# A change to a kernel

A Trainium2 kernel in Tile for eight cores. Each change is traced through the code before it is run; then its result is given, and at the end why.

## The inputs

From the reference program:

~~~python
kernel_name = 'mk_rec_standalone_d1_rec_r8_756f7b'
_drawn_inputs = setup_float32
def setup_float32(seed: int=0):
    np.random.seed(seed)
    _w = jnp.asarray
    def _rec_inputs():
        import jax
        import jax.numpy as jnp
        _rk = jax.random.key(0)
        r_x = -7.10856e-05 + 0.999911 * jax.random.normal(jax.random.fold_in(_rk, 1), (512, 512, 64), jnp.float32)
        return r_x
    r_x = _rec_inputs()
    def _L0_rec_setup():
        import jax, jax.numpy as jnp
        import numpy as np
        B, DIM, C = (256, 512, 64)
        INTER = DIM // 4
        EPS = 1e-05
        key = jax.random.key(0)
        ks = jax.random.split(key, 14)
        def n(k, shape, scale=0.05):
            return jax.random.normal(k, shape, dtype=jnp.float32) * scale
        return {'x': jax.random.normal(ks[0], (B, DIM, C), dtype=jnp.float32), 'W1': n(ks[1], (C, INTER, DIM)), 'b1': n(ks[2], (C, INTER)), 'g1': 1.0 + n(ks[3], (C, INTER)), 'be1': n(ks[4], (C, INTER)), 'm1': n(ks[5], (C, INTER)), 'v1': jax.random.uniform(ks[6], (C, INTER), dtype=jnp.float32, minval=0.5, maxval=1.5), 'W2': n(ks[7], (C, DIM, INTER)), 'b2': n(ks[8], (C, DIM)), 'g2': 1.0 + n(ks[9], (C, DIM)), 'be2': n(ks[10], (C, DIM)), 'm2': n(ks[11], (C, DIM)), 'v2': jax.random.uniform(ks[12], (C, DIM), dtype=jnp.float32, minval=0.5, maxval=1.5)}
    _L0_rec_all = _L0_rec_setup()
    _L0_rec_in = {k: v for k, v in _L0_rec_all.items() if k in ('W1', 'b1', 'g1', 'be1', 'm1', 'v1', 'W2', 'b2', 'g2', 'be2', 'm2', 'v2')}
    del _L0_rec_all
    return {'r_x': r_x, 'L0_rec_W1': _L0_rec_in['W1'], 'L0_rec_b1': _L0_rec_in['b1'], 'L0_rec_g1': _L0_rec_in['g1'], 'L0_rec_be1': _L0_rec_in['be1'], 'L0_rec_m1': _L0_rec_in['m1'], 'L0_rec_v1': _L0_rec_in['v1'], 'L0_rec_W2': _L0_rec_in['W2'], 'L0_rec_b2': _L0_rec_in['b2'], 'L0_rec_g2': _L0_rec_in['g2'], 'L0_rec_be2': _L0_rec_in['be2'], 'L0_rec_m2': _L0_rec_in['m2'], 'L0_rec_v2': _L0_rec_in['v2']}
def setup_float32(seed=0):
    import zlib
    import numpy as np
    out = dict(_drawn_inputs(seed))
    spreads = {}
    factors = {'L0_rec_b1': 5.659,
     'L0_rec_g1': 4.965,
     'L0_rec_be1': 5.899,
     'L0_rec_m1': 5.697,
     'L0_rec_g2': 200.0,
     'L0_rec_be2': 24.268,
     'L0_rec_v2': 21.836}
    for name, (base, spread) in spreads.items():
        noise = np.random.default_rng([zlib.crc32(name.encode()), seed]).standard_normal(out[name].shape)
        drawn = base * np.exp(spread * noise) if base else spread * noise
        out[name] = jnp.asarray(drawn.astype(out[name].dtype))
    for name, factor in factors.items():
        out[name] = (out[name] * factor).astype(out[name].dtype)
    return out
def setup_inputs():
    return {k: jnp.asarray(v).astype(jnp.bfloat16) for k, v in setup_float32(0).items()}
~~~

## The kernel

This version passes the check below.

~~~python
from contextlib import ExitStack
from concourse import bass, mybir
from concourse.kernels.custom_comms.operand import get_peer_info
from concourse.libnrt import ArmIdentity
from concourse.masks import make_identity
BF = mybir.dt.bfloat16
F32 = mybir.dt.float32
ACT = mybir.ActivationFunctionType
ALU = mybir.AluOpType
EPS = 1e-5
AXES = ("core_a", "core_b", "hbm")
def input_shard_spec():
    spec = {"r_x": (None, None, AXES)}
    for n in ("W1", "W2"):
        spec["L0_rec_" + n] = (AXES, None, None)
    for n in ("b1", "g1", "be1", "m1", "v1", "b2", "g2", "be2", "m2", "v2"):
        spec["L0_rec_" + n] = (AXES, None)
    return spec
def kernel(tc, ins, outs):
    nc = tc.nc
    pid = nc.partition_id()
    x = ins["r_x"]
    p = {k[len("L0_rec_"):]: v for k, v in ins.items() if k != "r_x"}
    out = outs[0]
    NC = 8
    NJ = 4
    NQ = 4
    NSLOT = 3
    by_logical = {}
    for k in range(128):
        a = ArmIdentity(k, n=128)
        by_logical[a.logical] = a
    with ExitStack() as es:
        const = es.enter_context(tc.tile_pool(name="const", bufs=1))
        raw = es.enter_context(tc.tile_pool(name="raw", bufs=5))
        work = es.enter_context(tc.tile_pool(name="work", bufs=2))
        ypool = es.enter_context(tc.tile_pool(name="ypool", bufs=3))
        opool = es.enter_context(tc.tile_pool(name="opool", bufs=4))
        tp = es.enter_context(tc.psum_pool(name="tp", bufs=3))
        hp = es.enter_context(tc.psum_pool(name="hp", bufs=2))
        yp = es.enter_context(tc.psum_pool(name="yp", bufs=3))
        recv = [const.tile([128, 7, 128, 8], BF, name=f"recv{s}") for s in range(NSLOT)]
        W1n = raw.tile([128, NC, 512], BF, name="W1n", tag="raw")
        W2n = raw.tile([128, NQ, NC, 128], BF, name="W2n", tag="raw")
        xn = []
        w1v = p["W1"][:, :, :].rearrange("c i d -> i c d")
        nc.sync.dma_start(out=W1n[:, 0:4, :], in_=w1v[:, 0:4, :])
        nc.sync.dma_start(out=W1n[:, 4:8, :], in_=w1v[:, 4:8, :])
        x0 = raw.tile([128, 512, NC], BF, name="x0", tag="raw")
        nc.scalar.dma_start(out=x0[:, 0:256, :], in_=x[0:128, 0:256, :])
        nc.scalar.dma_start(out=x0[:, 256:512, :], in_=x[0:128, 256:512, :])
        prm = const.tile([40, 5, 128], BF, name="prm")
        order = ("v", "g", "b", "m", "be")
        for n, nm in enumerate(order):
            nc.gpsimd.dma_start(
                out=prm[0:32, n, :], in_=p[nm + "2"][:, :].flatten().rearrange("(r e) -> r e", e=128)
            )
            nc.scalar.dma_start(out=prm[32:40, n, :], in_=p[nm + "1"][:, :])
        w2v = p["W2"][:, :, :].rearrange("c (q d) i -> d q c i", d=128)
        for q in range(NQ):
            nc.sync.dma_start(out=W2n[:, q, :, :], in_=w2v[:, q, :, :])
        xn.append(x0)
        for j in range(1, NJ):
            xj = raw.tile([128, 512, NC], BF, name=f"x{j}", tag="raw")
            nc.sync.dma_start(out=xj[:], in_=x[j * 128:(j + 1) * 128, :, :])
            xn.append(xj)
        ident = const.tile([128, 128], BF, name="ident")
        make_identity(nc, ident[:])
        identf = const.tile([128, 128], F32, name="identf")
        nc.vector.tensor_copy(identf[:], ident[:])
        ones = const.tile([2, 128], BF, name="ones")
        nc.vector.memset(ones[:], 1.0)
        st = const.tile([40, 2, 128], F32, name="st")
        tmp = const.tile([40, 128], F32, name="tmpf")
        epsc = const.tile([40, 1], F32, name="epsc")
        nc.vector.memset(epsc[:], EPS)
        nc.scalar.activation(tmp[:], prm[:, 0, :], ACT.Sqrt, bias=epsc[:])
        rs = const.tile([40, 128], F32, name="rs")
        nc.vector.reciprocal(rs[:], tmp[:])
        nc.vector.tensor_tensor(st[:, 0, :], rs[:], prm[:, 1, :], op=ALU.mult)
        nc.vector.tensor_tensor(tmp[:], prm[:, 2, :], prm[:, 3, :], op=ALU.subtract)
        nc.vector.tensor_tensor(tmp[:], tmp[:], st[:, 0, :], op=ALU.mult)
        nc.vector.tensor_tensor(st[:, 1, :], tmp[:], prm[:, 4, :], op=ALU.add)
        hilo = const.tile([32, 2, 128], BF, name="hilo")
        nc.vector.tensor_copy(hilo[:, 0, :], st[0:32, 1, :])
        nc.vector.tensor_tensor(hilo[:, 1, :], st[0:32, 1, :], hilo[:, 0, :], op=ALU.subtract)
        t2 = const.tile([2, NC, 512], BF, name="t2")
        for n in range(2):
            nc.scalar.dma_start(
                out=t2[n:n + 1, :, :].rearrange("o c (q d) -> o (c q) d", d=128), in_=hilo[:, n, :]
            )
        pst = hp.tile([128, 2, 40], F32, name="pst", tag="h")
        for n in range(2):
            nc.tensor.transpose(pst[:, n, :], st[:, n, :], identf[0:40, 0:40])
        stT = const.tile([128, 2, 40], F32, name="stT")
        nc.vector.tensor_copy(stT[:], pst[:])
        W1T = const.tile([128, NC, 4, 128], BF, name="W1T")
        W2T = const.tile([128, NQ, NC, 128], BF, name="W2T")
        W2s = const.tile([128, NQ, NC, 128], BF, name="W2s")
        def w1_pair(c0):
            t = tp.tile([128, 2, 4, 128], BF, name="w1t", tag="tp")
            for c in range(2):
                for k in range(4):
                    nc.tensor.transpose(t[:, c, k, :], W1n[:, c0 + c, k * 128:(k + 1) * 128], ident[:])
            nc.vector.tensor_copy(W1T[:, c0:c0 + 2, :, :], t[:])
        def w2_block(q):
            for c in range(NC):
                s = stT[:, 0, c * 4 + q:c * 4 + q + 1]
                if q == 0:
                    nc.vector.tensor_scalar_mul(W2s[:, q, c, :], W2n[:, q, c, :], s)
                else:
                    nc.scalar.activation(W2s[:, q, c, :], W2n[:, q, c, :], ACT.Copy, scale=s)
            t = tp.tile([128, NC, 128], BF, name="w2t", tag="tp")
            for c in range(NC):
                nc.tensor.transpose(t[:, c, :], W2s[:, q, c, :], ident[:])
            nc.vector.tensor_copy(W2T[:, q, :, :], t[:])
        def x_pair(j, xT, c0):
            t = tp.tile([128, 2, 4, 128], BF, name="xt", tag="tp")
            for c in range(2):
                for k in range(4):
                    nc.tensor.transpose(t[:, c, k, :], xn[j][:, k * 128:(k + 1) * 128, c0 + c], ident[:])
            nc.vector.tensor_copy(xT[:, c0:c0 + 2, :, :], t[:])
        def hidden(xT, hT, c0):
            ph = hp.tile([128, 4, 128], F32, name="ph", tag="h")
            for c in range(4):
                for k in range(4):
                    nc.tensor.matmul(
                        ph[:, c, :], W1T[:, c0 + c, k, :], xT[:, c0 + c, k, :], start=(k == 0), stop=(k == 3)
                    )
            for c in range(4):
                cc = 32 + c0 + c
                nc.scalar.activation(
                    hT[:, c0 + c, :], ph[:, c, :], ACT.Relu,
                    bias=stT[:, 1, cc:cc + 1], scale=stT[:, 0, cc:cc + 1],
                )
        def second(hT, y, q):
            for c0 in (0, 4):
                py = yp.tile([128, 4, 128], F32, name="py", tag="y")
                nc.tensor.matmul(
                    py[:], ones[:], t2[:, c0:c0 + 4, q * 128:(q + 1) * 128], start=True, stop=False
                )
                for c in range(4):
                    nc.tensor.matmul(
                        py[:, c, :], hT[:, c0 + c, :], W2T[:, q, c0 + c, :], start=False, stop=(c == 3)
                    )
                nc.scalar.activation(
                    y[:, q, :, c0:c0 + 4].rearrange("p d c -> p c d"), py[:], ACT.Sigmoid
                )
        ys = {}
        def compute(j):
            xT = work.tile([128, NC, 4, 128], BF, name="xT", tag="xT")
            hT = work.tile([128, NC, 128], BF, name="hT", tag="hT")
            y = ypool.tile([128, NQ, 128, NC], BF, name="y", tag="y")
            ys[j] = y
            for c0 in (0, 4):
                for cc in (c0, c0 + 2):
                    if j == 0:
                        w1_pair(cc)
                    x_pair(j, xT, cc)
                hidden(xT, hT, c0)
            for q in range(NQ):
                if j == 0:
                    w2_block(q)
                second(hT, y, q)
        cc = es.enter_context(
            tc.collective(
                replica_groups=[list(range(8))], shared_outs=[r[:] for r in recv], sems=16 + NSLOT
            )
        )
        got, credits = cc.sems[:16], cc.sems[16:]
        def exchange(k):
            j, q = divmod(k, NQ)
            s = k % NSLOT
            credit = credits[s]
            for arm in tc.SwitchCoreId([mybir.EngineType.Pool], n=128):
                rank = arm.logical % 8
                base = arm.logical - rank
                if rank == 0:
                    if k == 0:
                        cc.wait_entry_barrier(synchronizes=[recv[0][:]])
                    if k >= NSLOT:
                        for r in range(1, 8):
                            to = by_logical[base + r].pa
                            info = get_peer_info(arm.pa, to)
                            cc.remote_sem_update(
                                credit, pid=to.pnc, routing_id=to.rid,
                                dma_engine_mask=info.peer_dma_mask & -info.peer_dma_mask,
                                release=[recv[s][:]],
                            )
                    cc.wait_inc(got[k], inc_total(arm, base), acquire=[recv[s][:]])
                else:
                    if k >= NSLOT:
                        cc.wait_inc(credit, 1, acquire=[recv[s][:]], block_collective=True)
                    to = by_logical[base].pa
                    info = get_peer_info(arm.pa, to)
                    cc.remote_dma(
                        recv[s][:, rank - 1, :, :].rearrange("p d c -> p (d c)"),
                        ys[j][:, q, :, :].rearrange("p d c -> p (d c)"),
                        remote_sem=got[k], pid=to.pnc, routing_id=to.rid,
                        dma_engine_mask=info.peer_dma_mask,
                    )
        def inc_total(arm, base):
            return sum(
                get_peer_info(by_logical[base + r].pa, arm.pa).peer_dma_mask.bit_count() for r in range(1, 8)
            )
        def assemble(k):
            j, q = divmod(k, NQ)
            s = k % NSLOT
            with tc.If(pid == 0):
                for half in range(2):
                    d = slice(half * 64, half * 64 + 64)
                    o = opool.tile([128, 64, 64], BF, name="o", tag="o")
                    nc.vector.tensor_copy(o[:, :, 0:8], ys[j][:, q, d, :])
                    nc.vector.tensor_copy(
                        o[:, :, 8:64].rearrange("p d (r c) -> p r d c", c=8), recv[s][:, :, d, :]
                    )
                    d0 = q * 128 + half * 64
                    nc.sync.dma_start(out=out[j * 128:(j + 1) * 128, d0:d0 + 64, :], in_=o[:])
        compute(0)
        compute(1)
        for k in range(16):
            exchange(k)
            assemble(k)
            if k == 3:
                compute(2)
            if k == 7:
                compute(3)
~~~

## The check

Each version is built for the chip and then run in the instruction-level simulator with its race detector on. The run must end, and the outputs must be finite and agree with the reference within bounds. A version can fail by a data race, a semaphore race, a deadlock, NaN or inf, wrong values, a read of memory that it has not written, or a refusal by the build. The simulator fills memory that was never written with NaN and refuses most reads of bytes that still belong to an earlier tile. Tile gives a tile its slot at its first write; tiles of one tag take their slots in the order in which the code first writes them, while other ready work may be reordered; a deadlock over slots is found when the kernel is built.

## Change 1, to the kernel above

~~~diff
--- before.py
+++ after.py
@@ -18,116 +18,120 @@
     return spec
 def kernel(tc, ins, outs):
     nc = tc.nc
-    pid = nc.partition_id()
+    ET = mybir.EngineType
+    pid = nc.partition_id(engines=[ET.SP, ET.DVE])
     x = ins["r_x"]
     p = {k[len("L0_rec_"):]: v for k, v in ins.items() if k != "r_x"}
     out = outs[0]
     NC = 8
     NJ = 4
     NQ = 4
-    NSLOT = 3
-    by_logical = {}
-    for k in range(128):
-        a = ArmIdentity(k, n=128)
-        by_logical[a.logical] = a
+    NSLOT = 5
+    NCH = NJ * NQ
+    arms = [ArmIdentity(k, n=128) for k in range(128)]
+    by_logical = {a.logical: a for a in arms}
+    def credit_table():
+        rows = []
+        for a in arms:
+            row, used = [], 0
+            if a.logical % 8 == 0:
+                for r in (4, 5, 6, 7, 1, 2, 3):
+                    to = by_logical[a.logical + r]
+                    free = get_peer_info(a.pa, to.pa).peer_dma_mask & ~used
+                    bit = free & -free
+                    used |= bit
+                    row.append((int(to), bit.bit_length() - 1))
+            rows.append(tuple(row))
+        return tuple(rows)
+    table = credit_table()
     with ExitStack() as es:
         const = es.enter_context(tc.tile_pool(name="const", bufs=1))
-        raw = es.enter_context(tc.tile_pool(name="raw", bufs=5))
+        raw = es.enter_context(tc.tile_pool(name="raw", bufs=4))
         work = es.enter_context(tc.tile_pool(name="work", bufs=2))
-        ypool = es.enter_context(tc.tile_pool(name="ypool", bufs=3))
-        opool = es.enter_context(tc.tile_pool(name="opool", bufs=4))
+        ypool = es.enter_context(tc.tile_pool(name="ypool", bufs=5))
+        opool = es.enter_context(tc.tile_pool(name="opool", bufs=3))
         tp = es.enter_context(tc.psum_pool(name="tp", bufs=3))
         hp = es.enter_context(tc.psum_pool(name="hp", bufs=2))
         yp = es.enter_context(tc.psum_pool(name="yp", bufs=3))
         recv = [const.tile([128, 7, 128, 8], BF, name=f"recv{s}") for s in range(NSLOT)]
         W1n = raw.tile([128, NC, 512], BF, name="W1n", tag="raw")
+        xn = [raw.tile([128, 512, NC], BF, name="x0", tag="raw")]
         W2n = raw.tile([128, NQ, NC, 128], BF, name="W2n", tag="raw")
-        xn = []
-        w1v = p["W1"][:, :, :].rearrange("c i d -> i c d")
-        nc.sync.dma_start(out=W1n[:, 0:4, :], in_=w1v[:, 0:4, :])
-        nc.sync.dma_start(out=W1n[:, 4:8, :], in_=w1v[:, 4:8, :])
-        x0 = raw.tile([128, 512, NC], BF, name="x0", tag="raw")
-        nc.scalar.dma_start(out=x0[:, 0:256, :], in_=x[0:128, 0:256, :])
-        nc.scalar.dma_start(out=x0[:, 256:512, :], in_=x[0:128, 256:512, :])
         prm = const.tile([40, 5, 128], BF, name="prm")
-        order = ("v", "g", "b", "m", "be")
-        for n, nm in enumerate(order):
-            nc.gpsimd.dma_start(
-                out=prm[0:32, n, :], in_=p[nm + "2"][:, :].flatten().rearrange("(r e) -> r e", e=128)
-            )
-            nc.scalar.dma_start(out=prm[32:40, n, :], in_=p[nm + "1"][:, :])
-        w2v = p["W2"][:, :, :].rearrange("c (q d) i -> d q c i", d=128)
-        for q in range(NQ):
-            nc.sync.dma_start(out=W2n[:, q, :, :], in_=w2v[:, q, :, :])
-        xn.append(x0)
-        for j in range(1, NJ):
-            xj = raw.tile([128, 512, NC], BF, name=f"x{j}", tag="raw")
-            nc.sync.dma_start(out=xj[:], in_=x[j * 128:(j + 1) * 128, :, :])
-            xn.append(xj)
         ident = const.tile([128, 128], BF, name="ident")
         make_identity(nc, ident[:])
+        w1v = p["W1"][:, :, :].rearrange("c i d -> i c d")
+        w2v = p["W2"][:, :, :].rearrange("c (q d) i -> d q c i", d=128)
+        def load_w1(c0):
+            nc.sync.dma_start(out=W1n[:, c0:c0 + 2, :], in_=w1v[:, c0:c0 + 2, :])
+        def load_w2(q):
+            nc.sync.dma_start(out=W2n[:, q, :, :], in_=w2v[:, q, :, :])
+        with tc.manual_schedule(engines={ET.SP, ET.Activation}):
+            for n, nm in enumerate(("v", "g", "b", "m", "be")):
+                nc.scalar.dma_start(out=prm[32:40, n, :], in_=p[nm + "1"][:, :])
+                nc.gpsimd.dma_start(
+                    out=prm[0:32, n, :], in_=p[nm + "2"][:, :].flatten().rearrange("(r e) -> r e", e=128)
+                )
+            nc.sync.dma_start(out=xn[0][:, 0:256, :], in_=x[0:128, 0:256, :])
+            nc.sync.dma_start(out=xn[0][:, 256:512, :], in_=x[0:128, 256:512, :])
+            load_w1(0)
+            load_w1(2)
+            load_w2(0)
+            load_w1(4)
+            load_w1(6)
+            for q in range(1, NQ):
+                load_w2(q)
         identf = const.tile([128, 128], F32, name="identf")
-        nc.vector.tensor_copy(identf[:], ident[:])
-        ones = const.tile([2, 128], BF, name="ones")
-        nc.vector.memset(ones[:], 1.0)
+        sel = const.tile([32, NQ, 128], BF, name="sel")
+        mask = const.tile([32, NC], BF, name="mask")
+        selc = const.tile([32, NQ], BF, name="selc")
+        epsc = const.tile([40, 1], F32, name="epsc")
         st = const.tile([40, 2, 128], F32, name="st")
+        sq = const.tile([40, 128], F32, name="sq")
         tmp = const.tile([40, 128], F32, name="tmpf")
-        epsc = const.tile([40, 1], F32, name="epsc")
-        nc.vector.memset(epsc[:], EPS)
-        nc.scalar.activation(tmp[:], prm[:, 0, :], ACT.Sqrt, bias=epsc[:])
         rs = const.tile([40, 128], F32, name="rs")
-        nc.vector.reciprocal(rs[:], tmp[:])
-        nc.vector.tensor_tensor(st[:, 0, :], rs[:], prm[:, 1, :], op=ALU.mult)
-        nc.vector.tensor_tensor(tmp[:], prm[:, 2, :], prm[:, 3, :], op=ALU.subtract)
-        nc.vector.tensor_tensor(tmp[:], tmp[:], st[:, 0, :], op=ALU.mult)
-        nc.vector.tensor_tensor(st[:, 1, :], tmp[:], prm[:, 4, :], op=ALU.add)
         hilo = const.tile([32, 2, 128], BF, name="hilo")
-        nc.vector.tensor_copy(hilo[:, 0, :], st[0:32, 1, :])
-        nc.vector.tensor_tensor(hilo[:, 1, :], st[0:32, 1, :], hilo[:, 0, :], op=ALU.subtract)
-        t2 = const.tile([2, NC, 512], BF, name="t2")
-        for n in range(2):
-            nc.scalar.dma_start(
-                out=t2[n:n + 1, :, :].rearrange("o c (q d) -> o (c q) d", d=128), in_=hilo[:, n, :]
-            )
-        pst = hp.tile([128, 2, 40], F32, name="pst", tag="h")
-        for n in range(2):
-            nc.tensor.transpose(pst[:, n, :], st[:, n, :], identf[0:40, 0:40])
+        t2 = const.tile([32, 2, NC, 128], BF, name="t2")
         stT = const.tile([128, 2, 40], F32, name="stT")
-        nc.vector.tensor_copy(stT[:], pst[:])
         W1T = const.tile([128, NC, 4, 128], BF, name="W1T")
         W2T = const.tile([128, NQ, NC, 128], BF, name="W2T")
-        W2s = const.tile([128, NQ, NC, 128], BF, name="W2s")
+        warm = const.tile([128, 512], BF, name="warm")
+        dmy = const.tile([40, 1], F32, name="dmy")
         def w1_pair(c0):
             t = tp.tile([128, 2, 4, 128], BF, name="w1t", tag="tp")
             for c in range(2):
                 for k in range(4):
                     nc.tensor.transpose(t[:, c, k, :], W1n[:, c0 + c, k * 128:(k + 1) * 128], ident[:])
             nc.vector.tensor_copy(W1T[:, c0:c0 + 2, :, :], t[:])
-        def w2_block(q):
+        def w2_scale(q, eng):
             for c in range(NC):
-                s = stT[:, 0, c * 4 + q:c * 4 + q + 1]
-                if q == 0:
-                    nc.vector.tensor_scalar_mul(W2s[:, q, c, :], W2n[:, q, c, :], s)
-                else:
-                    nc.scalar.activation(W2s[:, q, c, :], W2n[:, q, c, :], ACT.Copy, scale=s)
+                s = stT[:, 0, c * NQ + q:c * NQ + q + 1]
+                eng.tensor_scalar_mul(W2n[:, q, c, :], W2n[:, q, c, :], s)
+        def w2_turn(q):
             t = tp.tile([128, NC, 128], BF, name="w2t", tag="tp")
             for c in range(NC):
-                nc.tensor.transpose(t[:, c, :], W2s[:, q, c, :], ident[:])
+                nc.tensor.transpose(t[:, c, :], W2n[:, q, c, :], ident[:])
             nc.vector.tensor_copy(W2T[:, q, :, :], t[:])
-        def x_pair(j, xT, c0):
-            t = tp.tile([128, 2, 4, 128], BF, name="xt", tag="tp")
+        def x_part(j, xT, c0, k0, act=False):
+            t = tp.tile([128, 4, 2, 128], BF, name="xt", tag="tp")
+            for c in range(4):
+                for k in range(2):
+                    d = slice((k0 + k) * 128, (k0 + k + 1) * 128)
+                    nc.tensor.transpose(t[:, c, k, :], xn[j][:, d, c0 + c], ident[:])
+            if act:
+                nc.scalar.copy(xT[:, :, k0:k0 + 2, :], t[:])
+            else:
+                nc.vector.tensor_copy(xT[:, :, k0:k0 + 2, :], t[:])
+        def hidden_mm(xT, c0):
+            ph = hp.tile([128, 2, 128], F32, name="ph", tag="h")
             for c in range(2):
                 for k in range(4):
-                    nc.tensor.transpose(t[:, c, k, :], xn[j][:, k * 128:(k + 1) * 128, c0 + c], ident[:])
-            nc.vector.tensor_copy(xT[:, c0:c0 + 2, :, :], t[:])
-        def hidden(xT, hT, c0):
-            ph = hp.tile([128, 4, 128], F32, name="ph", tag="h")
-            for c in range(4):
-                for k in range(4):
                     nc.tensor.matmul(
-                        ph[:, c, :], W1T[:, c0 + c, k, :], xT[:, c0 + c, k, :], start=(k == 0), stop=(k == 3)
+                        ph[:, c, :], W1T[:, c0 + c, k, :], xT[:, c0 % 4 + c, k, :], start=(k == 0), stop=(k == 3)
                     )
-            for c in range(4):
+            return ph
+        def hidden_act(ph, hT, c0):
+            for c in range(2):
                 cc = 32 + c0 + c
                 nc.scalar.activation(
                     hT[:, c0 + c, :], ph[:, c, :], ACT.Relu,
@@ -136,92 +140,157 @@
         def second(hT, y, q):
             for c0 in (0, 4):
                 py = yp.tile([128, 4, 128], F32, name="py", tag="y")
-                nc.tensor.matmul(
-                    py[:], ones[:], t2[:, c0:c0 + 4, q * 128:(q + 1) * 128], start=True, stop=False
-                )
+                for n in range(2):
+                    nc.tensor.matmul(py[:], sel[:, q, :], t2[:, n, c0:c0 + 4, :], start=(n == 0), stop=False)
                 for c in range(4):
                     nc.tensor.matmul(
                         py[:, c, :], hT[:, c0 + c, :], W2T[:, q, c0 + c, :], start=False, stop=(c == 3)
                     )
-                nc.scalar.activation(
-                    y[:, q, :, c0:c0 + 4].rearrange("p d c -> p c d"), py[:], ACT.Sigmoid
-                )
+                d = slice(q % 2 * 128, q % 2 * 128 + 128)
+                nc.scalar.activation(y[:, d, c0:c0 + 4].rearrange("p d c -> p c d"), py[:], ACT.Sigmoid)
         ys = {}
-        def compute(j):
-            xT = work.tile([128, NC, 4, 128], BF, name="xT", tag="xT")
-            hT = work.tile([128, NC, 128], BF, name="hT", tag="hT")
-            y = ypool.tile([128, NQ, 128, NC], BF, name="y", tag="y")
-            ys[j] = y
-            for c0 in (0, 4):
-                for cc in (c0, c0 + 2):
-                    if j == 0:
-                        w1_pair(cc)
-                    x_pair(j, xT, cc)
-                hidden(xT, hT, c0)
-            for q in range(NQ):
-                if j == 0:
-                    w2_block(q)
-                second(hT, y, q)
+        def new_y(j, h):
+            ys[j, h] = ypool.tile([128, 256, NC], BF, name="y", tag="y")
+            return ys[j, h]
         cc = es.enter_context(
             tc.collective(
-                replica_groups=[list(range(8))], shared_outs=[r[:] for r in recv], sems=16 + NSLOT
+                replica_groups=[list(range(8))], shared_outs=[r[:] for r in recv], sems=NCH + 1 + NSLOT
             )
         )
-        got, credits = cc.sems[:16], cc.sems[16:]
-        def exchange(k):
+        got, credits = cc.sems[:NCH + 1], cc.sems[NCH + 1:]
+        def inc_total(arm, base):
+            return sum(
+                get_peer_info(by_logical[base + r].pa, arm.pa).peer_dma_mask.bit_count() for r in range(1, 8)
+            )
+        def send(k, d0, nd, sem):
             j, q = divmod(k, NQ)
             s = k % NSLOT
-            credit = credits[s]
-            for arm in tc.SwitchCoreId([mybir.EngineType.Pool], n=128):
+            for arm in tc.SwitchCoreId([ET.Pool], n=128):
                 rank = arm.logical % 8
                 base = arm.logical - rank
                 if rank == 0:
-                    if k == 0:
+                    if k == 0 and d0 == 0:
                         cc.wait_entry_barrier(synchronizes=[recv[0][:]])
                     if k >= NSLOT:
-                        for r in range(1, 8):
-                            to = by_logical[base + r].pa
-                            info = get_peer_info(arm.pa, to)
-                            cc.remote_sem_update(
-                                credit, pid=to.pnc, routing_id=to.rid,
-                                dma_engine_mask=info.peer_dma_mask & -info.peer_dma_mask,
-                                release=[recv[s][:]],
-                            )
-                    cc.wait_inc(got[k], inc_total(arm, base), acquire=[recv[s][:]])
+                        cc.wait_inc(credits[s], 1, block_collective=True)
+                    cc.wait_inc(sem, inc_total(arm, base), acquire=[recv[s][:, :, d0:d0 + nd, :]])
                 else:
                     if k >= NSLOT:
-                        cc.wait_inc(credit, 1, acquire=[recv[s][:]], block_collective=True)
+                        cc.wait_inc(credits[s], 1, acquire=[recv[s][:]], block_collective=True)
                     to = by_logical[base].pa
                     info = get_peer_info(arm.pa, to)
+                    dy = q % 2 * 128 + d0
                     cc.remote_dma(
-                        recv[s][:, rank - 1, :, :].rearrange("p d c -> p (d c)"),
-                        ys[j][:, q, :, :].rearrange("p d c -> p (d c)"),
-                        remote_sem=got[k], pid=to.pnc, routing_id=to.rid,
+                        recv[s][:, rank - 1, d0:d0 + nd, :].rearrange("p d c -> p (d c)"),
+                        ys[j, q // 2][:, dy:dy + nd, :].rearrange("p d c -> p (d c)"),
+                        remote_sem=sem, pid=to.pnc, routing_id=to.rid,
                         dma_engine_mask=info.peer_dma_mask,
                     )
-        def inc_total(arm, base):
-            return sum(
-                get_peer_info(by_logical[base + r].pa, arm.pa).peer_dma_mask.bit_count() for r in range(1, 8)
-            )
-        def assemble(k):
+        def assemble(k, half):
             j, q = divmod(k, NQ)
             s = k % NSLOT
             with tc.If(pid == 0):
-                for half in range(2):
-                    d = slice(half * 64, half * 64 + 64)
-                    o = opool.tile([128, 64, 64], BF, name="o", tag="o")
-                    nc.vector.tensor_copy(o[:, :, 0:8], ys[j][:, q, d, :])
-                    nc.vector.tensor_copy(
-                        o[:, :, 8:64].rearrange("p d (r c) -> p r d c", c=8), recv[s][:, :, d, :]
-                    )
-                    d0 = q * 128 + half * 64
-                    nc.sync.dma_start(out=out[j * 128:(j + 1) * 128, d0:d0 + 64, :], in_=o[:])
-        compute(0)
-        compute(1)
-        for k in range(16):
-            exchange(k)
-            assemble(k)
+                d = slice(half * 64, half * 64 + 64)
+                dy = q % 2 * 128 + half * 64
+                o = opool.tile([128, 64, 64], BF, name="o", tag="o")
+                nc.vector.tensor_copy(o[:, :, 0:8], ys[j, q // 2][:, dy:dy + 64, :])
+                nc.vector.tensor_copy(
+                    o[:, :, 8:64].rearrange("p d (r c) -> p r d c", c=8), recv[s][:, :, d, :]
+                )
+                d0 = q * 128 + half * 64
+                nc.sync.dma_start(out=out[j * 128:(j + 1) * 128, d0:d0 + 64, :], in_=o[:])
+        xT = [work.tile([128, 4, 4, 128], BF, name="xT", tag="xT") for _ in range(2)]
+        hT = work.tile([128, NC, 128], BF, name="hT", tag="hT")
+        y0 = new_y(0, 0)
+        with tc.manual_schedule(engines={ET.PE, ET.DVE, ET.Activation}):
+            nc.vector.memset(warm[:], 0.0)
+            nc.vector.memset(epsc[:], EPS)
+            nc.scalar.activation(dmy[:], epsc[:], ACT.Sqrt)
+            nc.vector.tensor_copy(identf[:], ident[:])
+            nc.vector.tensor_reduce(
+                mask[:], ident[0:32, 0:32].rearrange("r (c q) -> r c q", q=NQ), axis=mybir.AxisListType.X, op=ALU.max
+            )
+            nc.vector.tensor_reduce(
+                selc[:], ident[0:32, 0:32].rearrange("r (c q) -> r q c", q=NQ), axis=mybir.AxisListType.X, op=ALU.max
+            )
+            nc.vector.tensor_copy(sel[:], selc[:, :, None].to_broadcast([32, NQ, 128]))
+            wp = yp.tile([128, 512], F32, name="wp", tag="y")
+            for _ in range(9):
+                nc.tensor.matmul(wp[:], warm[:, 0:128], warm[:], start=True, stop=True)
+            x_part(0, xT[0], 0, 0)
+            x_part(0, xT[1], 4, 0, act=True)
+            nc.scalar.activation(sq[:], prm[:, 0, :], ACT.Sqrt, bias=epsc[:])
+            nc.scalar.preload_act_table(ACT.Sigmoid)
+            x_part(0, xT[0], 0, 2)
+            x_part(0, xT[1], 4, 2, act=True)
+            w1_pair(0)
+            w1_pair(2)
+            nc.vector.reciprocal(rs[:], sq[:])
+            nc.vector.tensor_tensor(st[:, 0, :], rs[:], prm[:, 1, :], op=ALU.mult)
+            nc.vector.tensor_tensor(tmp[:], prm[:, 2, :], prm[:, 3, :], op=ALU.subtract)
+            nc.vector.tensor_tensor(tmp[:], tmp[:], st[:, 0, :], op=ALU.mult)
+            nc.vector.tensor_tensor(st[:, 1, :], tmp[:], prm[:, 4, :], op=ALU.add)
+            nc.vector.tensor_copy(hilo[:, 0, :], st[0:32, 1, :])
+            nc.vector.tensor_tensor(hilo[:, 1, :], st[0:32, 1, :], hilo[:, 0, :], op=ALU.subtract)
+            for n in range(2):
+                nc.vector.tensor_tensor(
+                    t2[:, n, :, :], hilo[:, n:n + 1, :].to_broadcast([32, NC, 128]),
+                    mask[:, :, None].to_broadcast([32, NC, 128]), op=ALU.mult,
+                )
+            ph0 = hidden_mm(xT[0], 0)
+            pst = yp.tile([128, 2, 40], F32, name="pst", tag="y")
+            for n in range(2):
+                nc.tensor.transpose(pst[:, n, :], st[:, n, :], identf[0:40, 0:40])
+            nc.vector.tensor_copy(stT[:], pst[:])
+            w2_scale(0, nc.gpsimd)
+            hidden_act(ph0, hT, 0)
+            hidden_act(hidden_mm(xT[0], 2), hT, 2)
+            w1_pair(4)
+            hidden_act(hidden_mm(xT[1], 4), hT, 4)
+            w2_turn(0)
+            w1_pair(6)
+            hidden_act(hidden_mm(xT[1], 6), hT, 6)
+            second(hT, y0, 0)
+            for q in range(1, NQ):
+                w2_scale(q, nc.vector)
+                w2_turn(q)
+                second(hT, y0 if q < 2 else new_y(0, 1), q)
+                if q == 2:
+                    y0 = ys[0, 1]
+        def load_x(j):
+            t = raw.tile([128, 512, NC], BF, name=f"x{j}", tag="raw")
+            nc.sync.dma_start(out=t[:], in_=x[j * 128:(j + 1) * 128, :, :])
+            xn.append(t)
+        for j in range(1, NJ):
+            load_x(j)
+        def block(j):
+            hT = work.tile([128, NC, 128], BF, name="hT", tag="hT")
+            for c0 in (0, 4):
+                xT = work.tile([128, 4, 4, 128], BF, name="xT", tag="xT")
+                x_part(j, xT, c0, 0)
+                x_part(j, xT, c0, 2)
+                for c in (c0, c0 + 2):
+                    hidden_act(hidden_mm(xT, c), hT, c)
+            for q in range(NQ):
+                if q % 2 == 0:
+                    y = new_y(j, q // 2)
+                second(hT, y, q)
+        send(0, 0, 64, got[NCH])
+        send(0, 64, 64, got[0])
+        for k in range(1, NQ):
+            send(k, 0, 128, got[k])
+        assemble(0, 0)
+        assemble(0, 1)
+        block(1)
+        for k in range(1, NCH):
+            if k >= NQ:
+                send(k, 0, 128, got[k])
+            if k + NSLOT - 1 < NCH:
+                s = (k - 1) % NSLOT
+                cc.remote_sem_update_broadcast(credits[s], signals=table, release=[recv[s][:]])
+            assemble(k, 0)
+            assemble(k, 1)
             if k == 3:
-                compute(2)
+                block(2)
             if k == 7:
-                compute(3)
+                block(3)
~~~

### Trace

1. Hunks, in the diff's order.
- `pid` is now taken on SP and DVE only; `NSLOT` 3 to 5; `NCH` = 16; `table` lists seven peers and one DMA bit each for every rank-0 arm.
- `raw` 5 to 4, `ypool` 3 to 5 (tile halved to [128, 256, 8]), `opool` 4 to 3.
- Loads are reordered under `manual_schedule`; x1..x3 move to `load_x`.
- `sel`, `mask`, `selc`, `t2` [32, 2, 8, 128] replace `ones` and the DMA-built `t2`; `W2s` goes and scaling is in place in `W2n`.
- `x_part`, `hidden_mm`, `hidden_act` replace `x_pair` and `hidden`; xT becomes four channels.
- `second` writes `y[:, d, ...]` with `q % 2`; `ys` is keyed by (j, h) through `new_y`.
- `sems` becomes 22; `send` replaces `exchange`; credits go through `remote_sem_update_broadcast`.
- Block 0 is written out by hand; `block(j)` serves j = 1..3.

2. Space. Does SBUF hold five recv slots? recv: 5 x 14336 = 71680. Other const tiles are near 28000. raw 4 x 8192 = 32768; work 2 x (4096 + 2048) = 12288; ypool 5 x 4096 = 20480; opool 3 x 8192 = 24576. The sum is about 190000 bytes, against roughly 208 KiB usable per partition as the Trainium skill's SBUF page gives. PSUM: 3 + 2 + 3 = 8 banks; `xt` is 4*2*128*2 = 2048 bytes, one bank. It fits.

3. `raw` slots. W1n, x0, W2n and x1 fill four. x2 needs a released slot; x0 is finished after the four `x_part(0, ...)` calls, W1n after `w1_pair(6)`, W2n after `w2_turn(3)`. None of those needs x2 or x3, and the SP loads of block 0 come first. No cycle appears.

4. Bias selection. Row r of the flattened parameters is c*4 + q. `mask` reduces ident viewed as (c q) over q, giving 1 where r // 4 == c; `selc` reduces the view `r q c` over c, giving 1 where r % 4 == q. Then `sel[:, q, :]` against `t2[:, n, c0:c0 + 4, :]` picks row 4c + q for each c, summed over hi and lo. Moving size is 4*128 = 512 columns, one bank. The `max` reduction accumulates nothing in low precision. `w2_scale` indexes `c * NQ + q`, the same order. Values agree.

5. PSUM flags. In `second`, `start=(n == 0)` clears the bank once, then all later matmuls accumulate over the written columns. In `hidden_mm`, the c = 1 group's start clears bits after the c = 0 group has ended, and data stays. Both are sound by the PSUM page's rule on zero regions.

6. Fixed engine order in block 0. PE: nine warm matmuls, `x_part` four times, `w1_pair(0)`, `w1_pair(2)`, `hidden_mm(xT[0], 0)`, `pst` transposes. DVE drains the tp tiles in the same order and then computes `st`. The Sqrt on ACT sits between two copies of `xt` and needs only `prm` and `epsc`. `stT` precedes `hidden_act(ph0, ...)`. Tag "h" has two slots, and each ph is drained before the third is needed. `w2_scale(0, nc.gpsimd)` touches SBUF only. No closed loop of waits.

7. Who writes y in block 0? The lines are:
`second(hT, y0, 0)`
`second(hT, y0 if q < 2 else new_y(0, 1), q)`
`if q == 2: y0 = ys[0, 1]`.
By hand: q = 0 writes tile A (ys[0, 0]) columns 0..127. q = 1: `q < 2` holds, so y0 = A, columns 128..255. q = 2: the else branch calls `new_y(0, 1)`, making tile B with ys[0, 1] = B; `second` writes B columns 0..127; then y0 = B.

8. Does q = 3 use y0 = B? The condition is still `q < 2`, false for 3, so the else branch runs once more: `new_y(0, 1)` allocates tile C and rebinds ys[0, 1] = C. `second` with q = 3 has `d = slice(128, 256)` and writes C columns 128..255 only. The assignment `y0 = ys[0, 1]` is never read afterwards, since q = 3 does not choose y0. So C columns 0..127 have no writer, and B holds the q = 2 result under no name.

9. Who reads C columns 0..127? `send(2, 0, 128, got[2])`: j, q = 0, 2; dy = 0; the source is `ys[0, 1][:, 0:128, :]`, looked up after block 0, so C. Each of ranks 1..7 sends those columns to recv[2]. On core 0, `assemble(2, 0)` and `assemble(2, 1)` copy `ys[0, 1][:, 0:64, :]` and `[:, 64:128, :]`, also C. Does another write reach C first? `block(1)` makes `new_y(1, 0)` and `new_y(1, 1)`, separate tiles. No.

10. What do those bytes hold? With five slots, A, B and C are the first three first-written y tiles. C likely takes a fresh slot; whether B, which has no reader, gave its slot back is not traced. A fresh slot was never written; a reused one would hold B's data. Both are unwritten bytes of tile C, and every schedule reads them.

11. Remaining y order: A, B, C, (1,0), (1,1), then (2,0) and (2,1) reuse early slots after the sends and assembles of chunks 0..3, which precede `block(2)`. No slot loop is seen.

12. Credits. The broadcast at k covers chunk k + 4: k = 1 gives s = 0 for chunk 5; k = 11 gives s = 0 for chunk 15. Eleven credits meet eleven waits, k = 5..15. Rank 0 also waits `cc.wait_inc(credits[s], 1, block_collective=True)`, while its table row names seven peers and not itself. Whether the broadcast also increments locally is in code not printed, and the Trainium skill does not say; in any case chunk 5 comes after chunk 2.

13. Chunk 0 uses got[16] and got[0] for its halves, each with its own `inc_total`; no semaphore serves two transfers at once there.

14. Weighing. The certain fault is step 8: the conditional re-allocates ys[0, 1] at q = 3, and chunk 2's send and assemble read half a tile that nobody wrote. It is met at chunk 2, before any credit is in use. The simulator fills such bytes with NaN, so NaN in the output is how it could also be reported, but the unwritten read comes first. The forecast is a read of never-written memory.

Verdict before the run: it reads memory that it has not written, or goes out of bounds (chance of passing: 3 in 100).

### Result

The version read memory that it had not written, or went out of bounds.

~~~text
concourse.bass_interp.WorkerFailure: Worker process crashed during simulation: 6 (exit code 1)
Worker 6 raised RuntimeError: Attempt to read data for sbuf tensor y_461 (id: 37) accessed memory that's uninitialized
~~~

## Trying a fix

Step 8 found this fault. `y_461` is likely its third y tile, read by worker 6 in `send(2, 0, 128, got[2])`. The second `new_y(0, 1)` call sets it off. A repair here can keep one tile for q = 2 and q = 3, as `block(j)` already does.

~~~diff
--- before.py
+++ after.py
@@ -255,7 +255,7 @@
                 w2_scale(q, nc.vector)
                 w2_turn(q)
-                second(hT, y0 if q < 2 else new_y(0, 1), q)
                 if q == 2:
-                    y0 = ys[0, 1]
+                    y0 = new_y(0, 1)
+                second(hT, y0, q)
         def load_x(j):
             t = raw.tile([128, 512, NC], BF, name=f"x{j}", tag="raw")
~~~

Now q = 2 writes columns 0..127 and q = 3 columns 128..255 of the one tile that chunks 2 and 3 read. Eight y tiles are made for five slots, one fewer than before, and space is unchanged. The risk is a fault hidden so far: rank 0 blocks on `credits[s]` from chunk 5, while its table row names only seven peers. If the broadcast gives no local count, a deadlock follows. The deliberate wait makes a local count more likely. Chance of passing: 76 in 100.

The patched version passed the check.

The run confirms that one tile for q = 2 and q = 3 cures the fault. That rank 0's blocking waits end is shown in the simulator only; the patched version was not run on a chip. The patch gives up no part of the change and adds no wait. Another place would be a `new_y(0, 1)` call before the loop. That `y_461` is the third tile was an inference.

## Why change 1 failed

The check forbids most reads of bytes that the tile's own writes never covered, the source read of this send among them. Before the change, `compute(j)` made one `y` tile and wrote all four q into it.

A chip would be harmed too (not run): by the code, chunk 2 of block 0 would send and assemble whatever those bytes held, while the real q = 2 result lay in a tile that no later line reads.

The trace in hindsight. The forecast was right, by the real cause: steps 7 to 9, with step 8 deciding. Three side remarks are false. Step 8: "under no name"; after `y0 = ys[0, 1]` the name `y0` still holds tile B, though no later line reads it. Step 6: "DVE drains the tp tiles in the same order"; the two `x_part(0, xT[1], 4, ..., act=True)` tiles are drained by `nc.scalar.copy` on ACT. Step 13: "no semaphore serves two transfers at once there"; got[16] and got[0] each take seven senders, which `inc_total` sums. Step 10 left fresh or reused slot open; the message's "uninitialized" points to a fresh one. Step 12 left open, in unprinted code, whether rank 0 gets its own credit; the patched version keeps those lines and passes, so the simulator accepts them. That says nothing of a chip.

To carry over. When a tile allocation moves into a conditional argument inside a loop, count how many trips call it and check that the tile left under the name was written in every column that its readers take.
